# A change to a kernel

A Trainium2 kernel in raw Bass. Each change is traced through the code before it is run; then its result is given, and at the end why.

## The inputs

From the reference program:

~~~python
kernel_name = 'mk_gnn_preln_d1_gnn_r32_3cd6ac'
~~~

The reference program's inputs, by name, type and shape:

~~~text
x: float32 [50000, 512]
src: int32 [25000]
dst: int32 [25000]
edge_attr_20: float32 [25000, 20]
edge_attr_3: float32 [25000, 3]
edge_weight: float32 [25000]
L0_gnn_W_in2f_s: float32 [128, 128]
L0_gnn_W_in2f_v: float32 [128, 128]
L0_gnn_Wf1: float32 [20, 128]
L0_gnn_bf1: float32 [128]
L0_gnn_Wf2: float32 [128, 768]
L0_gnn_bf2: float32 [768]
L0_gnn_W1_s: float32 [256, 128]
L0_gnn_W1_v: float32 [256, 128]
L0_gnn_W2_s: float32 [128, 128]
L0_gnn_W2_v: float32 [128, 128]
~~~

## The kernel

This version passes the check below. Parts that the changes do not touch are left out, as marked.

~~~python
import math
from contextlib import ExitStack
import concourse.bass as bass
from concourse import mybir
F32 = mybir.dt.float32
I32 = mybir.dt.int32
BF16 = mybir.dt.bfloat16
ALU = mybir.AluOpType
ACT = mybir.ActivationFunctionType
P = 128
N_NODES = 50000
N_EDGES = 25000
D = 512
C = 128
N_RBF = 20
EPS = 1e-5
LOG2 = math.log(2.0)
Y0 = 1.0 / math.sqrt(4.0 * math.pi)
Y1_SCALE = math.sqrt(3.0 / (4.0 * math.pi))
RANK_TILES = -(-N_EDGES // P)
CHUNK = 7
N_CHUNKS = RANK_TILES // CHUNK
UNROLL = 4
UNITS = (4, 3)
LAG = 4
DIGIT = 256
HIGHS = N_NODES // DIGIT + 1
ACT_HIGHS = (1, 3, 5)
HIGH_SLOTS = 3
PAD_KEY = HIGHS * DIGIT - 1
ATTR = 4 + N_RBF
REC = 32
W_NODE, W_SOURCE, W_WEIGHT, W_VEC, W_RBF = 0, 1, 2, 3, 6
GROUP = 4
REAL = P - 1
N_GROUPS = -(-N_EDGES // (GROUP * REAL))
SORTED = RANK_TILES * P
PAD_ROWS = 11
N_ROWS = 1 + SORTED + PAD_ROWS * P
SKIP = 65536.0
SLOTS = 4
assert RANK_TILES % CHUNK == 0 and N_CHUNKS % UNROLL == 0 and N_GROUPS % SLOTS == 2
assert N_ROWS > GROUP * REAL * (N_GROUPS + 2) + 1
COPY_CHUNKS = 100
COPY_FIRST = 40
COPY_PER_CHUNK = 2
def at_least(eng, sem, value):
    if not (isinstance(value, int) and value <= 0):
        eng.wait_ge(sem, value)
def wait_apart(eng, sem, value, passed):
    eng.wait_ge(sem, value)
    eng.sem_inc(passed, 1)
def gnn_kernel(nc, x, src_cols, src_rows, dst_cols, attrs, w_in_s, w_in_v, wf1, bf1, wf2, bf2,
               w1_s, w1_v, w2_s, w2_v, out):
    table = nc.dram_tensor("records_by_node", [N_ROWS, REC], F32, kind="Internal").ap()
    ctx = ExitStack()
    with ctx:
        def sb(name, shape, dt=F32):
            return ctx.enter_context(nc.sbuf_tensor(name, shape, dt))
        def sem(name):
            return ctx.enter_context(nc.semaphore(name))
        ident = sb("ident", [P, P])
        ones_m = sb("ones_m", [P, P])
        after = sb("after", [P, P])
        before = sb("before", [P, UNITS[0] * P])
        iota_f = sb("iota_f", [P, DIGIT])
        iota_b = sb("iota_b", [P, DIGIT], BF16)
        iota_p = sb("iota_p", [P, 2])
        zeros_b = sb("zeros_b", [P, DIGIT], BF16)
# ... lines 70 to 73 left out
        def part(room, start, *dims, dt=F32):
            per = 2 if dt == BF16 else 1
            flat = room[:, start:start + math.prod(dims) // per]
            if dt != F32:
                flat = flat.bitcast(dt)
            if len(dims) == 1:
                return flat
            names = "abcd"[:len(dims)]
            return flat.rearrange(f"p ({' '.join(names)}) -> p {' '.join(names)}", **dict(zip(names, dims)))
        TILE_KEYS = CHUNK * P
        onehot_t = part(prod_room, 0, 2, 2, TILE_KEYS, dt=BF16)
        keyrow = part(prod_room, 2 * TILE_KEYS, 2, TILE_KEYS, dt=I32)
        junk_same = part(prod_room, 4 * TILE_KEYS, 2, UNITS[0] * P, dt=BF16)
        onehot = part(prod_room, 4 * TILE_KEYS + UNITS[0] * P, CHUNK, 2, DIGIT, dt=BF16)
# ... lines 88 to 90 left out
        junk_look = part(y_room, 10 * DIGIT, 2, DIGIT)
        hirow = part(y_room, 12 * DIGIT, TILE_KEYS, dt=I32)
        assert 12 * DIGIT + TILE_KEYS <= 2 * GROUP * D
        key_i = sb("key_i", [P, RANK_TILES], I32)
        dst_i = sb("dst_i", [P, RANK_TILES], I32)
        digit_i = sb("digit_i", [P, 2, RANK_TILES], I32)
        digits = sb("digits", [P, 4, RANK_TILES])
        dig = sb("dig", [P, 2, 4, CHUNK])
        minus_p = sb("minus_p", [P, 1])
        high_far = sb("high_far", [P, HIGH_SLOTS + 1, HIGHS], BF16)
        high_far_t = sb("high_far_t", [P, CHUNK * P], BF16)
        row_total = sb("row_total", [P, 2])
        row_base = sb("row_base", [P, 2])
        looked = sb("looked", [P, 2, CHUNK])
# ... lines 105 to 109 left out
        wraw = sb("wraw", [P, 8, C])
        wf2_raw = sb("wf2_raw", [P, 4 * C])
        w_t = sb("w_t", [P, 2, C])
# ... lines 113 to 130 left out
        scale = sb("scale", [P, 2, GROUP])
# ... lines 132 to 146 left out
        psum = [ctx.enter_context(nc.psum_tensor(f"bank{i}", [P, 512], F32)) for i in range(8)]
        FB = psum[0:4]
        b_sq, b_z, b_seg, b_s = psum[4:8]
        counts_ps, off_ps, look_ps = psum[0], psum[1], psum[2:6]
        S = {}
# ... lines 152 to 168 left out
        SORT_LOOPS = N_CHUNKS // UNROLL
        N_LOOPS = N_GROUPS // SLOTS
        def steps(eng, step, first):
            for s in range(first, SLOTS):
                step(s, s // SLOTS, s % SLOTS)
            with eng.Fori(1, N_LOOPS) as i:
                for k in range(SLOTS):
                    step(SLOTS * i + k, i, k)
            for s in range(SLOTS * N_LOOPS, N_GROUPS):
                step(s, N_LOOPS, s % SLOTS)
        def loads(i, k, ahead, per):
            return per * 16 * (i + (k + ahead) // SLOTS + 1)
# ... lines 181 to 197 left out
            def load_keys(c, h):
                sp.dma_start(keyrow[:, h, :], rows[:, bass.ds(c * TILE_KEYS, TILE_KEYS)].to_broadcast([P, TILE_KEYS])).then_inc(chunk_keys[h], 16)
            def load_recs(c, hh):
                sp.dma_start(recs[:, hh, :, 2:2 + ATTR], attr[:, bass.ds(c * CHUNK, CHUNK), :]).then_inc(chunk_recs[hh], 16)
# ... lines 202 to 208 left out
            def copy(c):
                sp.dma_start(o5[bass.ds(c * per, per), :], x5[bass.ds(c * per, per), :]).then_inc(S["copied"], 16)
            for c in range(COPY_FIRST):
                copy(c)
            def next_keys(c, hh):
                sp.wait_ge(S["same_made"], (c - 1) * CHUNK + 2)
                load_keys(c, hh % 2)
                for n in range(COPY_PER_CHUNK):
                    copy(c * COPY_PER_CHUNK + (COPY_FIRST + n - 2 * COPY_PER_CHUNK))
# ... lines 218 to 232 left out
            def load_rec(g, slot):
                src = bass.AP(table.tensor, g * (GROUP * REAL * REC), [[REC, P], [REAL * REC, GROUP], [1, REC + 1]])
                sp.dma_start(rec[:, slot, :, :], src).then_inc(rec_in[slot], 16)
# ... lines 236 to 249 left out
        def _(g):
# ... lines 251 to 277 left out
            def step(s, i, k):
                q = (k + 3) % SLOTS
                n = s + 3
                if n < N_GROUPS + 1 if isinstance(n, int) else True:
# ... lines 282 to 285 left out
                    wait_apart(g, S["idx_made"], 5 * n + 1, S["pool_passed"])
                    pool.tensor_scalar(idx_f[:, 1, :], idx_f[:, 0, :], 1.0, -SKIP, ALU.min, ALU.mult).then_inc(S["idx_made"], 1)
                    g.wait_ge(S["idx_made"], 5 * n + 2)
                    pool.tensor_tensor(idx_f[:, 2, :], idx_f[:, 1, :], node, ALU.add).then_inc(S["idx_made"], 1)
                    wait_apart(g, S["idx_made"], 5 * n + 3, S["pool_passed"])
                    pool.tensor_scalar(scat_i[:, q, :], idx_f[:, 2, :], SKIP, None, ALU.add).then_inc(S["idx_made"], 1)
                    wait_apart(g, S["idx_made"], 5 * n + 4, S["pool_passed"])
                    pool.memset(scat_i[0:1, q, :], int(SKIP)).then_inc(S["idx_made"], 1)
                    vec = rec[:, q, :, W_VEC:W_VEC + 3]
                    at_least(g, S["rsq_made"], 2 * n)
                    pool.tensor_tensor(sq[:], vec, vec, ALU.mult).then_inc(S["squares"], 1)
                    g.wait_ge(S["squares"], 3 * n + 1)
                    pool.tensor_tensor(sq_sum[:], sq[:, :, 0], sq[:, :, 1], ALU.add).then_inc(S["squares"], 1)
# ... lines 299 to 303 left out
                    for j in range(GROUP):
                        pool.indirect_dma_start(xg[:, q, j, :], None, x,
                                                bass.IndirectOffsetOnAxis(ap=rec[:, q, j, W_SOURCE:W_SOURCE + 1].bitcast(I32), axis=0),
                                                bounds_check=last_node, oob_is_err=False).then_inc(xg_in[q], 16)
                p = s + 2
                if not isinstance(p, int) or 0 <= p < N_GROUPS:
# ... lines 310 to 313 left out
                    for j in range(GROUP):
                        pool.indirect_dma_start(xs[:, z, j, :], None, x,
                                                bass.IndirectOffsetOnAxis(ap=scat_i[:, z, j:j + 1], axis=0),
                                                bounds_check=last_node, oob_is_err=False).then_inc(xs_in[z], 16)
                if not isinstance(p, int) or p < N_GROUPS:
                    g.wait_ge(S["rsq_made"], 2 * n + 2)
                    pool.tensor_tensor(newt[:, 0, :], rsq[:, 1, :], rsq[:, 1, :], ALU.mult).then_inc(S["newton"], 1)
                    g.wait_ge(S["newton"], 4 * n + 1)
                    pool.tensor_tensor(newt[:, 1, :], newt[:, 0, :], var[:], ALU.mult).then_inc(S["newton"], 1)
                    wait_apart(g, S["newton"], 4 * n + 2, S["pool_passed"])
                    pool.tensor_scalar(newt[:, 2, :], newt[:, 1, :], -0.5, 1.5, ALU.mult, ALU.add).then_inc(S["newton"], 1)
                    g.wait_ge(S["newton"], 4 * n + 3)
                    at_least(g, S["unit_made"], n)
                    pool.tensor_tensor(newt[:, 3, :], newt[:, 2, :], rsq[:, 1, :], ALU.mult).then_inc(S["newton"], 1)
                    g.wait_ge(S["newton"], 4 * n + 4)
                    at_least(g, S["y_made"], 4 * s)
                    pool.tensor_tensor(unit[:, q, :, :], rec[:, q, :, W_VEC:W_VEC + 3],
                                       newt[:, 3, 4:8].rearrange("p (g a) -> p g a", a=1).to_broadcast([P, GROUP, 3]),
                                       ALU.mult).then_inc(S["unit_made"], 1)
                    if not isinstance(p, int) or p >= 0:
                        z = (k + 2) % SLOTS
                        at_least(g, S["sel_done"], s + 1)
                        pool.tensor_tensor(scale[:, k % 2, :], newt[:, 3, 0:4], rec[:, z, :, W_WEIGHT], ALU.mult).then_inc(S["scale_made"], 1)
                        wait_apart(g, S["scale_made"], 2 * p + 1, S["pool_passed"])
                        pool.memset(scale[0:1, k % 2, :], 1.0).then_inc(S["scale_made"], 1)
                if not isinstance(s, int) or s >= 0:
                    g.wait_ge(S["s_added"], s + 1)
                    g.wait_ge(S["copied"], 16 * COPY_CHUNKS)
                    g.sem_inc(S["pool_passed"], 1)
                    for j in range(GROUP):
                        pool.indirect_dma_start(out, bass.IndirectOffsetOnAxis(ap=scat_i[:, k, j:j + 1], axis=0),
                                                xs[:, k, j, :], None, bounds_check=last_node, oob_is_err=False).then_inc(rows_out[k], 16)
            g.wait_ge(S["zeroed"], 2)
            steps(g, step, -3)
            g.wait_ge(xg_in[N_GROUPS % SLOTS], 16 * GROUP * (N_LOOPS + 1))
        @block.scalar
        def _(a):
            act = nc.scalar.activation
            root = 1.0 / math.sqrt(C)
            mix = 1.0 / math.sqrt(2 * C)
            nc.scalar.preload_act_table_set("natural_log_exp_and_others")
            a.wait_ge(S["weights_in"], 16 * 13)
            for n, (dst, src, factor) in enumerate((
                    (w_a, wraw[:, 0, :], root), (w_b, wraw[:, 1, :], root),
                    (m_a, wraw[:, 2, :], mix * Y0), (m_b, wraw[:, 3, :], mix * Y1_SCALE / math.sqrt(3.0)),
                    (w2_sb, wraw[:, 6, :], root))):
                act(dst[:], src, ACT.Copy, scale=factor).then_inc(S["weights_made"], 1)
            for v in range(2):
                for b in range(2):
                    cols = wf2_raw[:, 2 * C * v:2 * C * (v + 1)].rearrange("p (c a) -> p a c", a=2)[:, b, :]
                    act(wf2_sb[:, 2 * v + b, :], cols, ACT.Copy).then_inc(S["weights_made"], 1)
            a.wait_ge(S["weights_t"], 1)
            act(w_t[:], b_sq[:, 0:2 * C].rearrange("p (a c) -> p a c", a=2), ACT.Copy).then_inc(S["weights_tc"], 1)
            a.wait_ge(S["weights_u"], 1)
            act(u_c[:], b_z[:, 0:C], ACT.Copy, scale=mix * root * Y1_SCALE).then_inc(S["weights_made"], 1)
            act(u_d[:], b_z[:, C:2 * C], ACT.Copy, scale=mix * root * Y0).then_inc(S["weights_made"], 1)
            a.sem_inc(S["high_made"], HIGH_SLOTS)
            def highs(tiles, slots, h, n):
                for m, (j, slot) in enumerate(zip(tiles, slots)):
                    a.wait_ge(S["high_made"], n + m + 1)
                    act(high_far[:, slot, :], iota_b[:, 0:HIGHS], ACT.Abs, bias=dig[:, h, 3, j:j + 1]).then_inc(S["high_far_made"], 1)
                for m, (j, slot) in enumerate(zip(tiles, slots)):
                    a.wait_ge(S["high_far_made"], n + m + 1)
                    act(onehot[:, j, 0, 0:HIGHS], high_far[:, slot, :], ACT.Relu, scale=-1.0, bias=1.0).then_inc(S["high_made"], 1)
            with a.Fori(0, SORT_LOOPS) as i:
                for hh in range(UNROLL):
                    c = UNROLL * i + hh
                    a.wait_ge(S["dig_made"], c + 1)
                    a.wait_ge(S["onehots_free"], c * CHUNK + ACT_HIGHS[-1] + 1)
                    highs(ACT_HIGHS, range(HIGH_SLOTS), hh % 2, c * len(ACT_HIGHS))
            def upper_counts(c, e):
                a.wait_ge(S["counts_moved"], 2 * c + e + 1)
                a.wait_ge(S["looked_up"], c * CHUNK + (UNITS[0] - UNITS[1] if e == 0 else UNITS[0]))
                act(counts_sb[:, e, 0, :, :], counts_ps[:].rearrange("p (a b) -> p a b", a=2), ACT.Copy).then_inc(S["counts_upper"], 1)
            def chunks(i, first=False):
                for hh in range(UNROLL):
                    c = UNROLL * i + hh
                    h = hh % 2
                    n = N_CHUNKS * len(ACT_HIGHS) + c * CHUNK
                    a.wait_ge(S["dig_made"], N_CHUNKS + c + 1)
                    if not (first and hh == 0):
                        a.wait_ge(S["counts_moved"], 2 * c)
                    highs((0, 1), (0, 1), h, n)
                    upper_counts(c, 0)
                    highs((2, 3), (2, 3), h, n + 2)
                    a.wait_ge(S["hirow_made"], c + 1)
                    at_least(a, S["high_t_made"], c)
                    act(high_far_t[:], hirow, ACT.Abs, bias=minus_p[:]).then_inc(S["high_t_far"], 1)
                    if not (first and hh == 0):
                        a.wait_ge(S["counts_moved"], 2 * c + 1)
                    highs((4, 5), (0, 1), h, n + 4)
                    a.wait_ge(S["high_t_far"], c + 1)
                    act(onehot_t[:, h, 0, :], high_far_t[:], ACT.Relu, scale=-1.0, bias=1.0).then_inc(S["high_t_made"], 1)
                    upper_counts(c, 1)
                    highs((6,), (2,), h, n + 6)
            chunks(0, first=True)
            with a.Fori(1, SORT_LOOPS) as i:
                chunks(i)
            def t_copy(f, i):
                a.wait_ge(S["t_ready"], 5 * f + i + 1)
                at_least(a, S["j_ready"], 5 * f)
                act(h_t[:, i, :], FB[(3 + i) % 4][:], ACT.Copy).then_inc(S["t_copied"], 1)
            def w_copy(f, i):
                bank, bias = ((0, 0), (1, 2), (3, 1), (1, 3))[i]
                a.wait_ge(S["w_ready"], 4 * f + i + 1)
                at_least(a, S["prod_done"], 6 * f)
                act(w_sb[:, i, :], FB[bank][:], ACT.Identity, bias=bf2_sb[:, bias:bias + 1]).then_inc(S["w_copied"], 1)
            def sq_copy(b, k, j):
                a.wait_ge(S["sq_ready"], 4 * b + j + 1)
                act(y[:, k % 2, j, 0:C], b_sq[:, 0:C], ACT.Copy).then_inc(S["ys_made"], 1)
                act(zq[:, j % 2, :], b_sq[:, C:2 * C], ACT.Copy).then_inc(S["sq_copied"], 1)
            def s_copy(b, j):
                a.wait_ge(S["seg_ready"], 4 * b + j + 1)
                at_least(a, S["st_ready"], b)
                act(s_sb[:, j, :], b_seg[:, 0:C], ACT.Copy).then_inc(S["s_copied"], 1)
            def carry(t, par, j):
                a.wait_ge(S["v_added"], t + 1)
                a.wait_ge(S["y_made"], t + 2)
                a.wait_ge(S["ys_made"], t + 2)
                act(y[0:1, par, j, :], b_seg[0:1, :], ACT.Copy).then_inc(S["carried"], 1)
            def step(s, i, k):
                b, f, n = s, s + 1, s + 3
                known = isinstance(s, int)
                back, front, pre = (not known or s >= 0), (not known or 0 <= s + 1 < N_GROUPS), (not known or s + 2 < N_GROUPS)
                if front:
                    a.wait_ge(S["ft_ready"], f + 1)
                    at_least(a, S["h1_ready"], f)
                    act(ft_sb[:], FB[1][0:N_RBF, :], ACT.Copy).then_inc(S["ft_copied"], 1)
                if back:
                    sq_copy(b, k, 0)
                    carry(4 * b - 1, k % 2, 0)
                if front:
                    a.wait_ge(S["h1_ready"], f + 1)
                    at_least(a, S["f_exp"], f)
                    act(fa[:, 0, :], FB[2][:], ACT.Abs, bias=bf1_sb[:]).then_inc(S["f_abs"], 1)
                if back:
                    sq_copy(b, k, 1)
                if front:
                    at_least(a, S["sp_done"], f)
                    act(fr[:], FB[2][:], ACT.Relu, bias=bf1_sb[:]).then_inc(S["h1_read"], 1)
                    a.wait_ge(S["f_abs"], f + 1)
                    at_least(a, S["f_ln"], f)
                    act(fa[:, 1, :], fa[:, 0, :], ACT.Exp, scale=-1.0).then_inc(S["f_exp"], 1)
                if back:
                    s_copy(b, 0)
                if front:
                    t_copy(f, 0)
                    a.wait_ge(S["f_exp"], f + 1)
                    act(fa[:, 2, :], fa[:, 1, :], ACT.Ln, bias=1.0).then_inc(S["f_ln"], 1)
                if back:
                    carry(4 * b, k % 2, 1)
# ... lines 465 to 478 left out
                if pre:
                    at_least(a, S["var_made"], s + 3)
                    a.wait_ge(S["squares"], 3 * n + 3)
                    at_least(a, S["rsq_made"], 2 * n)
                    act(rsq[:, 0, :], var[:], ACT.Ln).then_inc(S["rsq_made"], 1)
                    a.wait_ge(S["rsq_made"], 2 * n + 1)
                    at_least(a, S["newton"], 4 * n)
                    act(rsq[:, 1, :], rsq[:, 0, :], ACT.Exp, scale=-0.5).then_inc(S["rsq_made"], 1)
                if front:
                    w_copy(f, 1)
# ... lines 489 to 493 left out
                if back:
                    s_copy(b, 3)
                    a.wait_ge(S["st_ready"], b + 1)
                    at_least(a, S["b_exp"], b)
                    act(ba[:, 0, :], b_s[:], ACT.Abs).then_inc(S["b_abs"], 1)
                    at_least(a, S["ssp_done"], b)
                    act(br[:], b_s[:], ACT.Relu).then_inc(S["st_read"], 1)
                if front:
                    w_copy(f, 3)
                if back:
                    a.wait_ge(S["b_abs"], b + 1)
                    at_least(a, S["b_ln"], b)
                    act(ba[:, 1, :], ba[:, 0, :], ACT.Exp, scale=-1.0).then_inc(S["b_exp"], 1)
                    a.wait_ge(S["b_exp"], b + 1)
                    act(ba[:, 2, :], ba[:, 1, :], ACT.Ln, bias=1.0).then_inc(S["b_ln"], 1)
            a.wait_ge(S["zeroed"], 2)
            a.wait_ge(S["carry_start"], 1)
            steps(a, step, -3)
        @block.tensor
        def _(pe):
            mm, tr = nc.tensor.matmul, nc.tensor.transpose
            pe.wait_ge(S["consts"], 7)
            pe.wait_ge(S["weights_in"], 16 * 13)
            tr(b_sq[:, 0:C], wraw[:, 4, :], ident[:])
            tr(b_sq[:, C:2 * C], wraw[:, 5, :], ident[:]).then_inc(S["weights_t"], 1)
            pe.wait_ge(S["weights_tc"], 1)
            mm(b_z[:, 0:C], w_t[:, 0, :], wraw[:, 7, :], start=True, stop=True)
            mm(b_z[:, C:2 * C], w_t[:, 1, :], wraw[:, 7, :], start=True, stop=True).then_inc(S["weights_u"], 1)
            def add_counts(slot):
                for c in range(2):
                    rows = min(HIGHS - P * c, P)
                    m = mm(counts_ps[0:rows, DIGIT * c:DIGIT * (c + 1)], onehot[:, slot, 0, P * c:P * c + rows], onehot[:, slot, 1, :],
                           start=False, stop=False, skip_group_check=True)
                return m
            pe.sem_inc(S["onehots_free"], CHUNK)
            pe.sem_inc(S["looked_up"], UNITS[0])
            mm(counts_ps[:, 0:DIGIT], zeros_b[:, 0:P], zeros_b[:], start=True, stop=False, skip_group_check=True)
            mm(counts_ps[:, DIGIT:2 * DIGIT], zeros_b[:, 0:P], zeros_b[:], start=False, stop=False, skip_group_check=True)
            with pe.Fori(0, N_CHUNKS) as i:
                for k in range(CHUNK):
                    pe.wait_ge(S["onehots_made"], i * CHUNK + k + 1)
                    if k in ACT_HIGHS:
                        pe.wait_ge(S["high_made"], i * len(ACT_HIGHS) + ACT_HIGHS.index(k) + HIGH_SLOTS + 1)
                    add_counts(k).then_inc(S["onehots_free"], 1)
            pe.wait_ge(S["totals_made"], 1)
            mm(off_ps[:, 0:1], after[:], row_total[:, 0:1], start=True, stop=True)
            mm(off_ps[:, 1:2], after[:], row_total[:, 1:2], start=True, stop=False)
            mm(off_ps[:, 1:2], ones_m[:], row_total[:, 0:1], start=False, stop=True).then_inc(S["offsets_made"], 1)
            pe.wait_ge(S["base_made"], 1)
            mm(counts_ps[:], ident[:], base.rearrange("p a b -> p (a b)"), start=True, stop=False, skip_group_check=True).then_inc(S["counts_moved"], 1)
            with pe.Fori(0, SORT_LOOPS) as i:
                for hh in range(UNROLL):
                    for e, start in enumerate((0, UNITS[0])):
                        tiles = range(start, start + UNITS[e])
                        pe.wait_ge(S["counts_split"], 2 * (UNROLL * i + hh) + e + 1)
                        for j in tiles:
                            pe.wait_ge(S["onehots_made"], RANK_TILES + (UNROLL * i + hh) * CHUNK + j + 1)
                            pe.wait_ge(S["high_made"], N_CHUNKS * len(ACT_HIGHS) + (UNROLL * i + hh) * CHUNK + j + HIGH_SLOTS + 1)
                            m = add_counts(j)
                        m.then_inc(S["counts_moved"], 1)
# ... lines 554 to 556 left out
                        for j in tiles:
                            k = hh * CHUNK + j
                            pe.wait_ge(S["look_free"], i * (UNROLL * CHUNK) + k + 1)
                            for c in range(2):
                                for bits in range(2):
# ... lines 562 to 565 left out
            def scalars_out(b):
                pe.wait_ge(S["ssp_done"], b + 1)
                pe.wait_ge(S["st_read"], b + 1)
                for j in range(GROUP):
                    m = mm(b_s[:, tile[j]], ssp_t[:, tile[j]], w2_sb[:], start=True, stop=True)
                m.then_inc(S["s2_ready"], 1)
            def step(s, i, k):
# ... lines 573 to 577 left out
                def t_item(n):
                    bank = FB[(3 + n) % 4]
                    for j in range(GROUP):
                        if n == 4:
                            src = gsum[:, fp, 2, j, :]
                        elif n == 0:
                            src = xg[:, q, j, 0:C]
                        else:
                            src = xg[:, q, j, C:D].rearrange("p (c i) -> p i c", i=3)[:, n - 1, :]
                        m = tr(bank[:, tile[j]], src, ident[:])
                    m.then_inc(S["t_ready"], 1)
                def w_item(n):
                    bank, col = ((0, 0), (1, 2), (3, 1), (1, 3))[n]
                    mm(FB[bank][:], wf2_sb[:, col, :], sp_t[:], start=True, stop=True).then_inc(S["w_ready"], 1)
                def j_item(bank, w, n):
                    mm(FB[bank][:], w[:], h_t[:, n, :], start=True, stop=True).then_inc(S["j_ready"], 1)
                def scalar_messages(j):
                    at_least(pe, S["sq_copied"], 4 * b + j)
                    mm(b_sq[:, 0:C], prod[:, bp, 0, tile[j]], m_a[:], start=True, stop=False)
                    mm(b_sq[:, 0:C], prod[:, bp, 2, tile[j]], m_b[:], start=False, stop=True)
                    mm(b_sq[:, C:2 * C], prod[:, bp, 1, tile[j]], u_c[:], start=True, stop=True).then_inc(S["sq_ready"], 1)
                def vector_messages(j):
                    at_least(pe, S["y_made"], 4 * b + j)
                    for c in range(3):
                        m = mm(b_z[:, c * C:(c + 1) * C], prod[:, bp, 3 + c, tile[j]], u_d[:], start=True, stop=True)
                    m.then_inc(S["z_ready"], 1)
                def segment(j):
                    pe.wait_ge(S["y_made"], 4 * b + j + 1)
                    pe.wait_ge(S["carried"], 4 * b + j + 1)
                    mm(b_seg[:], sel[:, bp, j, :], y[:, bp, j, :], start=True, stop=True).then_inc(S["seg_ready"], 1)
# ... lines 608 to 685 left out
            mm(b_seg[:, 0:DIGIT], zeros_b[:, 0:P], zeros_b[:], start=True, stop=True)
            mm(b_seg[:, DIGIT:2 * DIGIT], zeros_b[:, 0:P], zeros_b[:], start=True, stop=True).then_inc(S["carry_start"], 1)
            steps(pe, step, -1)
            scalars_out(N_GROUPS - 1)
        @block.vector
        def _(d):
            v = nc.vector
            d.sem_inc(S["look_free"], len(look_ps))
            d.sem_inc(S["same_made"], 2)
            d.wait_ge(S["keys_in"], 32)
            v.tensor_single_scalar(digit_i[:, 0, :], key_i[:], 8, ALU.arith_shift_right).then_inc(S["digits_made"], 1)
            v.tensor_single_scalar(digit_i[:, 1, :], key_i[:], DIGIT - 1, ALU.bitwise_and).then_inc(S["digits_made"], 1)
            d.wait_ge(S["iotas"], 2)
            v.tensor_copy(iota_b[:], iota_f[:]).then_inc(S["digits_made"], 1)
            v.tensor_copy(digits[:, 2, :], key_i[:]).then_inc(S["digits_made"], 1)
            d.wait_ge(S["digits_made"], 4)
            v.tensor_copy(digits[:, 0:2, :], digit_i[:]).then_inc(S["digits_made"], 1)
            v.tensor_scalar(minus_p[:], iota_p[:, 0:1], -1.0, None, ALU.mult).then_inc(S["digits_made"], 1)
            d.wait_ge(S["digits_made"], 5)
            v.tensor_scalar(digits[:, 3, :], digits[:, 0, :], -1.0, None, ALU.mult).then_inc(S["digits_made"], 1)
            d.wait_ge(S["digits_made"], 7)
            def onehots(h, j, high):
                if high:
                    v.tensor_scalar(onehot[:, j, 0, 0:HIGHS], iota_b[:, 0:HIGHS], dig[:, h, 0, j:j + 1], None, ALU.is_equal)
                v.tensor_scalar(onehot[:, j, 1, :], iota_b[:], dig[:, h, 1, j:j + 1], None, ALU.is_equal).then_inc(S["onehots_made"], 1)
            with d.Fori(0, SORT_LOOPS) as i:
                for hh in range(UNROLL):
                    c = UNROLL * i + hh
                    h = hh % 2
                    v.tensor_copy(dig[:, h, :, :], digits[:, :, bass.ds(c * CHUNK, CHUNK)]).then_inc(S["dig_made"], 1)
                    d.wait_ge(S["dig_made"], c + 1)
                    for j in range(CHUNK):
                        d.wait_ge(S["onehots_free"], c * CHUNK + j + 1)
                        onehots(h, j, j not in ACT_HIGHS)
            d.wait_ge(S["onehots_free"], RANK_TILES + CHUNK)
            v.tensor_copy(count.rearrange("p a b -> p (a b)"), counts_ps[:]).then_inc(S["hist_step"], 1)
            d.wait_ge(S["hist_step"], 1)
            d.wait_ge(S["consts"], 7)
            for c in range(2):
                v.tensor_tensor_scan(upto[:, c, :], before[:, 0:DIGIT], count[:, c, :], 0.0, ALU.mult, ALU.add).then_inc(S["hist_step"], 1)
            d.wait_ge(S["hist_step"], 3)
            v.tensor_copy(row_total[:], upto[:, :, DIGIT - 1]).then_inc(S["totals_made"], 1)
            d.wait_ge(S["totals_made"], 1)
            v.tensor_tensor(upto, upto, count, ALU.subtract).then_inc(S["hist_step"], 1)
            d.wait_ge(S["offsets_made"], 1)
            v.tensor_scalar(row_base[:], off_ps[:, 0:2], 1.0, None, ALU.add).then_inc(S["hist_step"], 1)
            d.wait_ge(S["hist_step"], 5)
            for c in range(2):
                m = v.tensor_scalar(base[:, c, :], upto[:, c, :], row_base[:, c:c + 1], None, ALU.add)
            m.then_inc(S["base_made"], 1)
            def look(bank, slot, h, j, t):
                d.wait_ge(S["looked_up"], t + 1 + UNITS[0])
                d.wait_ge(S["look_free"], t - 2 + len(look_ps) + 1)
                v.scalar_tensor_tensor(out=junk_look[:, slot, :], in0=iota_f[:], scalar=dig[:, h, 1, j:j + 1],
                                       in1=look_ps[bank][:, 0:DIGIT], op0=ALU.is_equal, op1=ALU.mult,
                                       accum_out=looked[:, h, j:j + 1]).then_inc(S["look_free"], 1)
            def places(c, hh):
                h = hh % 2
                d.wait_ge(S["look_free"], (c + 1) * CHUNK + len(look_ps))
                v.tensor_tensor(place[:], looked[:, h, :], same[:, h, :], ALU.add).then_inc(S["place_summed"], 1)
                d.wait_ge(S["place_summed"], c + 1)
                v.tensor_copy(place_i[:, hh, :], place[:]).then_inc(S["places_made"], 1)
            def chunks(i, first=False):
                for hh in range(UNROLL):
                    c = UNROLL * i + hh
                    h = hh % 2
                    v.tensor_copy(dig[:, h, :, :], digits[:, :, bass.ds(c * CHUNK, CHUNK)]).then_inc(S["dig_made"], 1)
                    d.wait_ge(chunk_keys[h], 16 * (2 * i + hh // 2 + 1))
                    at_least(d, S["high_t_far"], c)
                    v.tensor_single_scalar(hirow, keyrow[:, h, :], 8, ALU.arith_shift_right).then_inc(S["hirow_made"], 1)
                    d.wait_ge(chunk_recs[hh], 16 * i + 16)
                    v.tensor_copy(recs[:, hh, :, W_NODE], digits[:, 2, bass.ds(c * CHUNK, CHUNK)])
                    v.tensor_copy(recs[:, hh, :, W_SOURCE].bitcast(I32), dst_i[:, bass.ds(c * CHUNK, CHUNK)])
                    d.wait_ge(S["hirow_made"], c + 1)
                    d.wait_ge(S["dig_made"], N_CHUNKS + c + 1)
                    v.tensor_scalar(onehot_t[:, h, 1, :], hirow, iota_p[:, 1:2], None, ALU.is_equal).then_inc(S["onehot_t_made"], 1)
                    for j in range(CHUNK):
                        k = hh * CHUNK + j
                        t = c * CHUNK + j
                        e = int(j >= UNITS[0])
                        r = j - e * UNITS[0]
                        if r == 0 and not (first and hh == 0):
                            d.wait_ge(S["counts_moved"], 2 * c + e)
                        onehots(h, j, False)
                        d.wait_ge(S["same_made"], t + 1)
                        v.scalar_tensor_tensor(out=junk_same[:, k % 2, 0:(r + 1) * P], in0=keyrow[:, h, (j - r) * P:(j + 1) * P], scalar=dig[:, h, 2, j:j + 1],
                                               in1=before[:, (UNITS[0] - 1 - r) * P:UNITS[0] * P], op0=ALU.is_equal, op1=ALU.mult,
                                               accum_out=same[:, h, j:j + 1]).then_inc(S["same_made"], 1)
                        if not (first and k < LAG):
                            kk = (k - LAG) % (UNROLL * CHUNK)
                            look(kk % 4, kk % 2, (kk // CHUNK) % 2, kk % CHUNK, t - LAG)
                        if r == 0:
                            d.wait_ge(S["counts_upper"], 2 * c + e + 1)
                            v.tensor_tensor(counts_sb[:, e, 1, :, :], counts_ps[:].rearrange("p (a b) -> p a b", a=2),
                                            counts_sb[:, e, 0, :, :], ALU.subtract).then_inc(S["counts_split"], 1)
                        if j == LAG - 1 and not (first and hh == 0):
                            places(c - 1, (hh - 1) % UNROLL)
            chunks(0, first=True)
            with d.Fori(1, SORT_LOOPS) as i:
                chunks(i)
            for k in range(UNROLL * CHUNK - LAG, UNROLL * CHUNK):
                look(k % 4, k % 2, (k // CHUNK) % 2, k % CHUNK, RANK_TILES - UNROLL * CHUNK + k)
            places(N_CHUNKS - 1, UNROLL - 1)
            def add_scalars(b, slot):
                d.wait_ge(S["s2_ready"], b + 1)
                v.tensor_tensor(xs[:, slot, :, 0:C], b_s[:].rearrange("p (g c) -> p g c", g=GROUP), xs[:, slot, :, 0:C], ALU.add).then_inc(S["s_added"], 1)
            def step(s, i, k):
                b, f, p = s, s + 1, s + 2
# ... lines 794 to 799 left out
                def combine(j):
                    d.wait_ge(S["z_ready"], 4 * b + j + 1)
                    d.wait_ge(S["sq_copied"], 4 * b + j + 1)
                    for c in range(3):
                        m = v.scalar_tensor_tensor(out=y[:, bp, j, (c + 1) * C:(c + 2) * C], in0=zq[:, j % 2, :], scalar=unit[:, k, j, c:c + 1],
                                                   in1=b_z[:, c * C:(c + 1) * C], op0=ALU.mult, op1=ALU.add)
                    m.then_inc(S["y_made"], 1)
                def add_vectors(j):
                    if j == 0:
                        d.wait_ge(xs_in[k], loads(i, k, 0, GROUP))
                    d.wait_ge(S["s_copied"], 4 * b + j + 1)
                    xv = xs[:, k, j, C:D].rearrange("p (c i) -> p i c", i=3)
                    v.tensor_tensor(xv, b_seg[:, C:D].rearrange("p (i c) -> p i c", i=3), xv, ALU.add).then_inc(S["v_added"], 1)
                def product(n, bank, w):
                    v.tensor_tensor(prod[:, fp, n, :], FB[bank][:], w_sb[:, w, :], ALU.mult).then_inc(S["prod_done"], 1)
                def projected(c):
                    for j in range(GROUP):
                        if c == 2:
                            d.wait_ge(S["g_part"], 4 * p + j + 1)
                        v.scalar_tensor_tensor(out=gsum[:, bp, c, j, :], in0=hv[j][:, c, :], scalar=unit[:, z, j, c:c + 1],
                                               in1=gsum[:, bp, c - 1, j, :], op0=ALU.mult, op1=ALU.add).then_inc(S["pre_made"] if c == 2 else S["g_part"], 1)
                def statistics(slot, j):
                    v.bn_stats(stats[:, j, :], xg[:, slot, j, :]).then_inc(S["stats_made"], 1)
                def next_product(n, bank, w):
                    d.wait_ge(S["j_ready"], 5 * f + (1, 1, 2, 3, 4, 5)[n])
                    if n < 4:
                        d.wait_ge(S["w_copied"], 4 * f + n + 1)
                    product(n, bank, w)
                def selection(tiles):
                    for j in tiles:
                        v.tensor_scalar(sel[:, fp, j, :], FB[0][:, j * P:(j + 1) * P], rec[:, q, j, W_NODE:W_NODE + 1],
                                        scale[:, fp, j:j + 1], ALU.is_equal, ALU.mult).then_inc(S["sel_made"], 1)
                def normalise(tiles):
                    for j in tiles:
                        v.tensor_scalar(xg[:, z, j, :], xg[:, z, j, :], mv[:, j, 0:1], 0.0, ALU.subtract, ALU.max).then_inc(S["h_made"], 1)
# ... lines 835 to 913 left out
_OUTS = [((N_NODES, D), "float32")]
def kernel(**inputs):
# ... lines 916 to 931 left out
    for name, value in given.items():
        value = _np.ascontiguousarray(value)
        arrays[f"in_{name}_dram"] = value
        args.append(nc.dram_tensor(f"in_{name}_dram", value.shape, _mybir.dt.from_np(value.dtype), kind="ExternalInput").ap())
    for i, (shape, dtype) in enumerate(_OUTS):
        dt = _mybir.dt.from_np(_np.dtype(dtype))
        args.append(nc.dram_tensor(f"out_{i}_dram", shape, dt, kind="ExternalOutput").ap())
# ... lines 939 to 942 left out
~~~

## The check

Each version is built for the chip and then run in the instruction-level simulator with its race detector on. The run must end, and the outputs must be finite and agree with the reference within bounds. A version can fail by a data race, a semaphore race, a deadlock, NaN or inf, wrong values, a read of memory that it has not written, or a refusal by the build. The simulator fills memory that was never written with NaN and refuses most reads of bytes that still belong to an earlier tile.

## Change 1, to the kernel above

~~~diff
--- before.py
+++ after.py
@@ -42,8 +42,8 @@
 assert RANK_TILES % CHUNK == 0 and N_CHUNKS % UNROLL == 0 and N_GROUPS % SLOTS == 2
 assert N_ROWS > GROUP * REAL * (N_GROUPS + 2) + 1
 COPY_CHUNKS = 100
-COPY_FIRST = 40
-COPY_PER_CHUNK = 2
+COPY_FIRST = 22
+COPY_PER_CHUNK = 3
 def at_least(eng, sem, value):
     if not (isinstance(value, int) and value <= 0):
         eng.wait_ge(sem, value)
@@ -94,8 +94,8 @@
         key_i = sb("key_i", [P, RANK_TILES], I32)
         dst_i = sb("dst_i", [P, RANK_TILES], I32)
         digit_i = sb("digit_i", [P, 2, RANK_TILES], I32)
-        digits = sb("digits", [P, 4, RANK_TILES])
-        dig = sb("dig", [P, 2, 4, CHUNK])
+        digits = sb("digits", [P, 4, RANK_TILES + CHUNK])
+        dig = sb("dig", [P, UNROLL, 4, CHUNK])
         minus_p = sb("minus_p", [P, 1])
         high_far = sb("high_far", [P, HIGH_SLOTS + 1, HIGHS], BF16)
         high_far_t = sb("high_far_t", [P, CHUNK * P], BF16)
@@ -352,7 +352,24 @@
             root = 1.0 / math.sqrt(C)
             mix = 1.0 / math.sqrt(2 * C)
             nc.scalar.preload_act_table_set("natural_log_exp_and_others")
+            a.sem_inc(S["high_made"], HIGH_SLOTS)
+            def highs(tiles, slots, hh, n, free=None):
+                for m, (j, slot) in enumerate(zip(tiles, slots)):
+                    a.wait_ge(S["high_made"], n + m + 1)
+                    act(high_far[:, slot, :], iota_b[:, 0:HIGHS], ACT.Abs, bias=dig[:, hh, 3, j:j + 1]).then_inc(S["high_far_made"], 1)
+                for m, (j, slot) in enumerate(zip(tiles, slots)):
+                    if free is not None:
+                        a.wait_ge(S["onehots_free"], free + j + 1)
+                    a.wait_ge(S["high_far_made"], n + m + 1)
+                    act(onehot[:, j, 0, 0:HIGHS], high_far[:, slot, :], ACT.Relu, scale=-1.0, bias=1.0).then_inc(S["high_made"], 1)
+            with a.Fori(0, SORT_LOOPS) as i:
+                for hh in range(UNROLL):
+                    c = UNROLL * i + hh
+                    a.wait_ge(S["dig_made"], c + 1)
+                    highs(ACT_HIGHS, range(HIGH_SLOTS), hh, c * len(ACT_HIGHS), free=c * CHUNK)
             a.wait_ge(S["weights_in"], 16 * 13)
+            a.wait_ge(S["weights_t"], 1)
+            act(w_t[:], b_sq[:, 0:2 * C].rearrange("p (a c) -> p a c", a=2), ACT.Copy).then_inc(S["weights_tc"], 1)
             for n, (dst, src, factor) in enumerate((
                     (w_a, wraw[:, 0, :], root), (w_b, wraw[:, 1, :], root),
                     (m_a, wraw[:, 2, :], mix * Y0), (m_b, wraw[:, 3, :], mix * Y1_SCALE / math.sqrt(3.0)),
@@ -362,25 +379,9 @@
                 for b in range(2):
                     cols = wf2_raw[:, 2 * C * v:2 * C * (v + 1)].rearrange("p (c a) -> p a c", a=2)[:, b, :]
                     act(wf2_sb[:, 2 * v + b, :], cols, ACT.Copy).then_inc(S["weights_made"], 1)
-            a.wait_ge(S["weights_t"], 1)
-            act(w_t[:], b_sq[:, 0:2 * C].rearrange("p (a c) -> p a c", a=2), ACT.Copy).then_inc(S["weights_tc"], 1)
             a.wait_ge(S["weights_u"], 1)
             act(u_c[:], b_z[:, 0:C], ACT.Copy, scale=mix * root * Y1_SCALE).then_inc(S["weights_made"], 1)
             act(u_d[:], b_z[:, C:2 * C], ACT.Copy, scale=mix * root * Y0).then_inc(S["weights_made"], 1)
-            a.sem_inc(S["high_made"], HIGH_SLOTS)
-            def highs(tiles, slots, h, n):
-                for m, (j, slot) in enumerate(zip(tiles, slots)):
-                    a.wait_ge(S["high_made"], n + m + 1)
-                    act(high_far[:, slot, :], iota_b[:, 0:HIGHS], ACT.Abs, bias=dig[:, h, 3, j:j + 1]).then_inc(S["high_far_made"], 1)
-                for m, (j, slot) in enumerate(zip(tiles, slots)):
-                    a.wait_ge(S["high_far_made"], n + m + 1)
-                    act(onehot[:, j, 0, 0:HIGHS], high_far[:, slot, :], ACT.Relu, scale=-1.0, bias=1.0).then_inc(S["high_made"], 1)
-            with a.Fori(0, SORT_LOOPS) as i:
-                for hh in range(UNROLL):
-                    c = UNROLL * i + hh
-                    a.wait_ge(S["dig_made"], c + 1)
-                    a.wait_ge(S["onehots_free"], c * CHUNK + ACT_HIGHS[-1] + 1)
-                    highs(ACT_HIGHS, range(HIGH_SLOTS), hh % 2, c * len(ACT_HIGHS))
             def upper_counts(c, e):
                 a.wait_ge(S["counts_moved"], 2 * c + e + 1)
                 a.wait_ge(S["looked_up"], c * CHUNK + (UNITS[0] - UNITS[1] if e == 0 else UNITS[0]))
@@ -393,19 +394,19 @@
                     a.wait_ge(S["dig_made"], N_CHUNKS + c + 1)
                     if not (first and hh == 0):
                         a.wait_ge(S["counts_moved"], 2 * c)
-                    highs((0, 1), (0, 1), h, n)
+                    highs((0, 1), (0, 1), hh, n)
                     upper_counts(c, 0)
-                    highs((2, 3), (2, 3), h, n + 2)
+                    highs((2, 3), (2, 3), hh, n + 2)
                     a.wait_ge(S["hirow_made"], c + 1)
                     at_least(a, S["high_t_made"], c)
                     act(high_far_t[:], hirow, ACT.Abs, bias=minus_p[:]).then_inc(S["high_t_far"], 1)
                     if not (first and hh == 0):
                         a.wait_ge(S["counts_moved"], 2 * c + 1)
-                    highs((4, 5), (0, 1), h, n + 4)
+                    highs((4, 5), (0, 1), hh, n + 4)
                     a.wait_ge(S["high_t_far"], c + 1)
                     act(onehot_t[:, h, 0, :], high_far_t[:], ACT.Relu, scale=-1.0, bias=1.0).then_inc(S["high_t_made"], 1)
                     upper_counts(c, 1)
-                    highs((6,), (2,), h, n + 6)
+                    highs((6,), (2,), hh, n + 6)
             chunks(0, first=True)
             with a.Fori(1, SORT_LOOPS) as i:
                 chunks(i)
@@ -512,19 +513,13 @@
         @block.tensor
         def _(pe):
             mm, tr = nc.tensor.matmul, nc.tensor.transpose
-            pe.wait_ge(S["consts"], 7)
-            pe.wait_ge(S["weights_in"], 16 * 13)
-            tr(b_sq[:, 0:C], wraw[:, 4, :], ident[:])
-            tr(b_sq[:, C:2 * C], wraw[:, 5, :], ident[:]).then_inc(S["weights_t"], 1)
-            pe.wait_ge(S["weights_tc"], 1)
-            mm(b_z[:, 0:C], w_t[:, 0, :], wraw[:, 7, :], start=True, stop=True)
-            mm(b_z[:, C:2 * C], w_t[:, 1, :], wraw[:, 7, :], start=True, stop=True).then_inc(S["weights_u"], 1)
             def add_counts(slot):
                 for c in range(2):
                     rows = min(HIGHS - P * c, P)
                     m = mm(counts_ps[0:rows, DIGIT * c:DIGIT * (c + 1)], onehot[:, slot, 0, P * c:P * c + rows], onehot[:, slot, 1, :],
                            start=False, stop=False, skip_group_check=True)
                 return m
+            pe.wait_ge(S["consts"], 7)
             pe.sem_inc(S["onehots_free"], CHUNK)
             pe.sem_inc(S["looked_up"], UNITS[0])
             mm(counts_ps[:, 0:DIGIT], zeros_b[:, 0:P], zeros_b[:], start=True, stop=False, skip_group_check=True)
@@ -535,6 +530,12 @@
                     if k in ACT_HIGHS:
                         pe.wait_ge(S["high_made"], i * len(ACT_HIGHS) + ACT_HIGHS.index(k) + HIGH_SLOTS + 1)
                     add_counts(k).then_inc(S["onehots_free"], 1)
+            pe.wait_ge(S["weights_in"], 16 * 13)
+            tr(b_sq[:, 0:C], wraw[:, 4, :], ident[:])
+            tr(b_sq[:, C:2 * C], wraw[:, 5, :], ident[:]).then_inc(S["weights_t"], 1)
+            pe.wait_ge(S["weights_tc"], 1)
+            mm(b_z[:, 0:C], w_t[:, 0, :], wraw[:, 7, :], start=True, stop=True)
+            mm(b_z[:, C:2 * C], w_t[:, 1, :], wraw[:, 7, :], start=True, stop=True).then_inc(S["weights_u"], 1)
             pe.wait_ge(S["totals_made"], 1)
             mm(off_ps[:, 0:1], after[:], row_total[:, 0:1], start=True, stop=True)
             mm(off_ps[:, 1:2], after[:], row_total[:, 1:2], start=True, stop=False)
@@ -697,26 +698,30 @@
             v.tensor_single_scalar(digit_i[:, 1, :], key_i[:], DIGIT - 1, ALU.bitwise_and).then_inc(S["digits_made"], 1)
             d.wait_ge(S["iotas"], 2)
             v.tensor_copy(iota_b[:], iota_f[:]).then_inc(S["digits_made"], 1)
-            v.tensor_copy(digits[:, 2, :], key_i[:]).then_inc(S["digits_made"], 1)
+            v.tensor_copy(digits[:, 2, 0:RANK_TILES], key_i[:]).then_inc(S["digits_made"], 1)
             d.wait_ge(S["digits_made"], 4)
-            v.tensor_copy(digits[:, 0:2, :], digit_i[:]).then_inc(S["digits_made"], 1)
+            v.tensor_copy(digits[:, 0:2, 0:RANK_TILES], digit_i[:]).then_inc(S["digits_made"], 1)
             v.tensor_scalar(minus_p[:], iota_p[:, 0:1], -1.0, None, ALU.mult).then_inc(S["digits_made"], 1)
             d.wait_ge(S["digits_made"], 5)
-            v.tensor_scalar(digits[:, 3, :], digits[:, 0, :], -1.0, None, ALU.mult).then_inc(S["digits_made"], 1)
+            v.tensor_scalar(digits[:, 3, 0:RANK_TILES], digits[:, 0, 0:RANK_TILES], -1.0, None, ALU.mult).then_inc(S["digits_made"], 1)
             d.wait_ge(S["digits_made"], 7)
-            def onehots(h, j, high):
+            v.tensor_copy(digits[:, :, RANK_TILES:RANK_TILES + CHUNK], digits[:, :, 0:CHUNK]).then_inc(S["digits_made"], 1)
+            v.tensor_copy(dig[:, 0, :, :], digits[:, :, 0:CHUNK]).then_inc(S["dig_made"], 1)
+            d.wait_ge(S["digits_made"], 8)
+            def next_digits(c, hh):
+                v.tensor_copy(dig[:, (hh + 1) % UNROLL, :, :], digits[:, :, bass.ds((c + 1) * CHUNK, CHUNK)]).then_inc(S["dig_made"], 1)
+            def onehots(hh, j, high):
                 if high:
-                    v.tensor_scalar(onehot[:, j, 0, 0:HIGHS], iota_b[:, 0:HIGHS], dig[:, h, 0, j:j + 1], None, ALU.is_equal)
-                v.tensor_scalar(onehot[:, j, 1, :], iota_b[:], dig[:, h, 1, j:j + 1], None, ALU.is_equal).then_inc(S["onehots_made"], 1)
+                    v.tensor_scalar(onehot[:, j, 0, 0:HIGHS], iota_b[:, 0:HIGHS], dig[:, hh, 0, j:j + 1], None, ALU.is_equal)
+                v.tensor_scalar(onehot[:, j, 1, :], iota_b[:], dig[:, hh, 1, j:j + 1], None, ALU.is_equal).then_inc(S["onehots_made"], 1)
             with d.Fori(0, SORT_LOOPS) as i:
                 for hh in range(UNROLL):
                     c = UNROLL * i + hh
-                    h = hh % 2
-                    v.tensor_copy(dig[:, h, :, :], digits[:, :, bass.ds(c * CHUNK, CHUNK)]).then_inc(S["dig_made"], 1)
+                    next_digits(c, hh)
                     d.wait_ge(S["dig_made"], c + 1)
                     for j in range(CHUNK):
                         d.wait_ge(S["onehots_free"], c * CHUNK + j + 1)
-                        onehots(h, j, j not in ACT_HIGHS)
+                        onehots(hh, j, j not in ACT_HIGHS)
             d.wait_ge(S["onehots_free"], RANK_TILES + CHUNK)
             v.tensor_copy(count.rearrange("p a b -> p (a b)"), counts_ps[:]).then_inc(S["hist_step"], 1)
             d.wait_ge(S["hist_step"], 1)
@@ -733,12 +738,12 @@
             for c in range(2):
                 m = v.tensor_scalar(base[:, c, :], upto[:, c, :], row_base[:, c:c + 1], None, ALU.add)
             m.then_inc(S["base_made"], 1)
-            def look(bank, slot, h, j, t):
+            def look(bank, slot, hh, j, t):
                 d.wait_ge(S["looked_up"], t + 1 + UNITS[0])
                 d.wait_ge(S["look_free"], t - 2 + len(look_ps) + 1)
-                v.scalar_tensor_tensor(out=junk_look[:, slot, :], in0=iota_f[:], scalar=dig[:, h, 1, j:j + 1],
+                v.scalar_tensor_tensor(out=junk_look[:, slot, :], in0=iota_f[:], scalar=dig[:, hh, 1, j:j + 1],
                                        in1=look_ps[bank][:, 0:DIGIT], op0=ALU.is_equal, op1=ALU.mult,
-                                       accum_out=looked[:, h, j:j + 1]).then_inc(S["look_free"], 1)
+                                       accum_out=looked[:, hh % 2, j:j + 1]).then_inc(S["look_free"], 1)
             def places(c, hh):
                 h = hh % 2
                 d.wait_ge(S["look_free"], (c + 1) * CHUNK + len(look_ps))
@@ -749,7 +754,7 @@
                 for hh in range(UNROLL):
                     c = UNROLL * i + hh
                     h = hh % 2
-                    v.tensor_copy(dig[:, h, :, :], digits[:, :, bass.ds(c * CHUNK, CHUNK)]).then_inc(S["dig_made"], 1)
+                    next_digits(c, hh)
                     d.wait_ge(chunk_keys[h], 16 * (2 * i + hh // 2 + 1))
                     at_least(d, S["high_t_far"], c)
                     v.tensor_single_scalar(hirow, keyrow[:, h, :], 8, ALU.arith_shift_right).then_inc(S["hirow_made"], 1)
@@ -766,14 +771,14 @@
                         r = j - e * UNITS[0]
                         if r == 0 and not (first and hh == 0):
                             d.wait_ge(S["counts_moved"], 2 * c + e)
-                        onehots(h, j, False)
+                        onehots(hh, j, False)
                         d.wait_ge(S["same_made"], t + 1)
-                        v.scalar_tensor_tensor(out=junk_same[:, k % 2, 0:(r + 1) * P], in0=keyrow[:, h, (j - r) * P:(j + 1) * P], scalar=dig[:, h, 2, j:j + 1],
+                        v.scalar_tensor_tensor(out=junk_same[:, k % 2, 0:(r + 1) * P], in0=keyrow[:, h, (j - r) * P:(j + 1) * P], scalar=dig[:, hh, 2, j:j + 1],
                                                in1=before[:, (UNITS[0] - 1 - r) * P:UNITS[0] * P], op0=ALU.is_equal, op1=ALU.mult,
                                                accum_out=same[:, h, j:j + 1]).then_inc(S["same_made"], 1)
                         if not (first and k < LAG):
                             kk = (k - LAG) % (UNROLL * CHUNK)
-                            look(kk % 4, kk % 2, (kk // CHUNK) % 2, kk % CHUNK, t - LAG)
+                            look(kk % 4, kk % 2, kk // CHUNK, kk % CHUNK, t - LAG)
                         if r == 0:
                             d.wait_ge(S["counts_upper"], 2 * c + e + 1)
                             v.tensor_tensor(counts_sb[:, e, 1, :, :], counts_ps[:].rearrange("p (a b) -> p a b", a=2),
@@ -784,7 +789,7 @@
             with d.Fori(1, SORT_LOOPS) as i:
                 chunks(i)
             for k in range(UNROLL * CHUNK - LAG, UNROLL * CHUNK):
-                look(k % 4, k % 2, (k // CHUNK) % 2, k % CHUNK, RANK_TILES - UNROLL * CHUNK + k)
+                look(k % 4, k % 2, k // CHUNK, k % CHUNK, RANK_TILES - UNROLL * CHUNK + k)
             places(N_CHUNKS - 1, UNROLL - 1)
             def add_scalars(b, slot):
                 d.wait_ge(S["s2_ready"], b + 1)
~~~

### Trace

1. Hunks in order.
 - `COPY_FIRST` 40 to 22, `COPY_PER_CHUNK` 2 to 3: indices of the x to out copies on the SP queue, semaphore `copied`.
 - `digits` widened to 203 columns, `dig` from 2 slots to `UNROLL` = 4.
 - Scalar: `sem_inc(high_made, 3)`, `highs` and the first sort loop move ahead of the weight work. `highs` takes the slot `hh` and an optional per-tile `onehots_free` wait. `w_t` is made before the other copies.
 - Scalar second pass: `highs` uses `hh`.
 - Tensor: the weight transposes and products (banks 4 and 5) move after the histogram loop.
 - Vector: ranges 0:`RANK_TILES`, seven wrap-around columns, `dig` slot 0 filled beforehand, `next_digits` fills one chunk ahead. `look` and the junk operations use the four slots.

2. Copies. `RANK_TILES` = 196, `N_CHUNKS` = 28, `SORT_LOOPS` = 7. `next_keys` copies index `c * 3 + (22 + n - 6)`. At c=2 that is 22, 23, 24, which follows directly on `range(COPY_FIRST)`. At c=27 it is 97, 98, 99. With c=2..27 the total is 22 + 78 = 100, as `g.wait_ge(S["copied"], 16 * COPY_CHUNKS)` needs. The old numbers give 40 + 52 = 92, so eight more must have come from the calling code, which is left out. A tail computed from the constants would now be empty. The printed lines show no gap.

3. Are the wider digits written before they are read? `digits_made` counts shift 1, mask 2, `iota_b` 3, row 2 4, rows 0:2 5, `minus_p` 6, row 3 7. After `wait_ge(digits_made, 7)` all four rows of columns 0..195 exist. The copy into 196:203 reads 0:7, with no overlap. `wait_ge(digits_made, 8)` precedes every `next_digits`, the only reader of 196:203. The last read is `(27+1)*7` = 196 to 203, exactly the width. `dig` slot 0 reads 0:7 after the same wait at 7. Shapes are [P,4,7] on both sides. The growth is 336 bytes per partition.

4. `dig_made` counts. The fill gives 1. `next_digits(c)` gives c+2 and puts chunk c+1 in slot `(hh+1)%4`. Vector waits `c + 1` before using slot hh: c=0 needs 1 (the fill), c=1 needs 2 (from `next_digits(0)`), c=27 needs 28. Pass one ends at 29 with chunk 0's digits in slot 0 again. Pass two waits `N_CHUNKS + c + 1`: 29 at c=0, 30 at c=1, 56 at c=27. Each names the copy that wrote the slot. The Trainium skill's Vector page warns that a scalar pointer read just after its write is stale without a semaphore. These waits cover that.

5. Can `next_digits(c)` overwrite digits that Scalar still reads? It replaces chunk c-3. In pass one Vector has passed `onehots_free >= (c-1)*7+7` = 7c. Less the initial 7, Tensor has finished through chunk c-2. Tensor waited on `high_made` for those tiles, so Scalar's Abs reads of chunk c-3 are over. At c=27 the write of slot 0 replaces chunk 24, and 25 is finished. In pass two, at the start of c, Vector has passed `counts_moved >= 2*(c-1)+1`, which with the base matmul's 1 means chunk c-2 is complete. At c=0 it has passed `onehots_free` at 203. `look` reads at most one chunk back: for k<4, kk=24..27 and `kk // CHUNK` is 3, while slot 1 is being filled. `looked[:, hh % 2]` matches `h` in `places`.

6. Pass-one Scalar. Abs for chunk c waits `high_made >= 3c+m+1`, so with the initial 3 the previous Relu on that slot is done. The Relu for tile j waits `onehots_free >= 7c+j+1`. At c=0 this is 2, 4, 6 against 7. At c=1, j=1 it is 9 = 7+2, so Tensor has finished tile 1 of chunk 0, the reader of that buffer. Same for j=5 at c=27: 195 = 7 + 188. `iota_b` is complete because `dig_made` comes after Vector's wait on `digits_made` 7.

7. The early signal is the suspicious place. `dig_made` now reaches 29 at the start of Vector's chunk 27 in pass one. Formerly it came only after the histogram. Scalar's `chunks(0, first=True)` at hh=0 skips the `counts_moved` wait and its `highs` passes no `free`. May the Relu into `onehot[:, 0, 0]` land while Tensor still reads chunk 27? Before `chunks(0)` Scalar executes `a.wait_ge(S["weights_t"], 1)` and `a.wait_ge(S["weights_u"], 1)`. Both increments now sit on Tensor instructions after the whole histogram loop. The Trainium skill's TensorE page says matmuls complete in program order, so `weights_t` implies all 196 tile reads are done. Vector's own writes to those slots preceded Tensor's through `onehots_made`. That closes it for tiles 0 to 6.

8. Did the old signal guard anything else? Scalar now writes `onehot` while Vector works on `count`, `upto` and `base`. Their definitions are in left-out lines (88 to 90); `junk_look` starting at `10 * DIGIT` of `y_room` leaves room for them there, while `onehot` is in `prod_room`. `counts_sb` is written only after `counts_moved` 1, which follows the base matmul. `hirow` is read after `hirow_made`. The `high_far` slots: Abs 0 waits for 85, meaning Relu 82, the last of slot 0. Slot 1 waits for 86, meaning Relu 83.

9. Later chunks: scalar writes of slots 0..3 wait `counts_moved` 2c, which is the value after chunk c-1's first unit. Slots 4..6 wait 2c+1. `onehot_t[:, h, 0]` waits `hirow_made` c+1, behind Vector's looks of chunk c-2. None leaned on `dig_made`.

10. Banks. `b_sq` is bank 4, `b_z` bank 5, both also in `look_ps`. The weight writes come before any look. Vector reads banks 0 and 1 meanwhile. Scalar reads bank 4 before `weights_tc`, on which Tensor waits. Its bank 5 reads (`u_c`, `u_d`) precede the second-pass `high_made` and `counts_upper` on Scalar's FIFO. Tensor waits on `high_made` and `counts_split` before the looks. The zero regions of banks 4 and 5 do not touch bank 0's open group.

11. Deadlock? Scalar's loop needs Vector's digits and Tensor's initial 7. Tensor needs `consts`, then both makers. After the loop Tensor needs `weights_in` and `weights_tc`; Scalar, finished with pass one, waits `weights_t`, then supplies `weights_tc`. Vector waits on `offsets_made`, after that exchange. No cycle. The increment total of `weights_made` stays 11.

12. Forecast: a pass. The riskiest access is the first second-pass Relu into `onehot[:, 0, 0]` after the early `dig_made` 29. It is closed by `a.wait_ge(S["weights_t"], 1)` with the transposes moved behind the histogram. What remains is the left-out copy tail and the room layout.

Verdict before the run: it passes the check (chance of passing: 88 in 100).

### Result

The version passed the check.

## Why change 1 passed

A near version read memory that it had not written, or went out of bounds:

~~~text
RuntimeError: Attempt to read data for sbuf tensor zeros_b (id: 13) accessed memory that's uninitialized
~~~

From that version to this one (the hunks that bear on the fault; 10 others are left out):

~~~diff
--- before.py
+++ after.py
@@ -520,4 +520,5 @@
                            start=False, stop=False, skip_group_check=True)
                 return m
+            pe.wait_ge(S["consts"], 7)
             pe.sem_inc(S["onehots_free"], CHUNK)
             pe.sem_inc(S["looked_up"], UNITS[0])
@@ -530,5 +531,4 @@
                         pe.wait_ge(S["high_made"], i * len(ACT_HIGHS) + ACT_HIGHS.index(k) + HIGH_SLOTS + 1)
                     add_counts(k).then_inc(S["onehots_free"], 1)
-            pe.wait_ge(S["consts"], 7)
             pe.wait_ge(S["weights_in"], 16 * 13)
             tr(b_sq[:, 0:C], wraw[:, 4, :], ident[:])
~~~

The change moves Tensor's weight transposes and products behind the histogram loop, and the waits that stood in front of them could have moved too. The most fragile one is `pe.wait_ge(S["consts"], 7)`. It guards `ident` for the transposes and also the first reads of `zeros_b`, in `mm(counts_ps[:, 0:DIGIT], zeros_b[:, 0:P], zeros_b[:], start=True, ...)` and the matmul after it. In the kernel before the change this wait opened the Tensor block and so covered both.

The near version had the wait behind the loop, next to `pe.wait_ge(S["weights_in"], 16 * 13)`. Nothing printed then held the two seeding matmuls until `zeros_b` was filled, and the message names exactly that tensor as uninitialized. The version here has the wait before `pe.sem_inc(S["onehots_free"], CHUNK)`, ahead of both reads. The line that fills `zeros_b` is not printed; that it counts towards `consts` is likely, from the message and the pass.

The rule is in the code and the message: a wait that covers several readers must stay ahead of the earliest. The Trainium skill's architecture page supports it, since engines run independently and meet only through semaphores. The early `dig_made` signal is held separately by `a.wait_ge(S["weights_t"], 1)`, whose increment now follows the histogram.

On a chip. No chip run of this version is shown, and a pass in the simulator leaves that open.

The trace in hindsight. Step 7 decided the forecast: it found that `dig_made` reaches 29 early and closed it with `weights_t`, incremented after all 196 tiles. The gap is the risk the near version showed. Step 11 says "Tensor needs `consts`", but only for deadlock; no step asks who fills `zeros_b` before the first seeding matmul or notes that the `consts` wait stays ahead of it. Step 2 inferred eight further copies from left-out lines and step 8 inferred the layout of `count`, `upto` and `base`; the pass shows, for the simulator only, that neither the copy count nor the layout broke this version; it does not show the left-out lines.

To carry over. When a block is moved later on an engine and its waits are split from it, list every remaining earlier instruction that each wait also covered, including the operands of seeding matmuls, and check that the wait still comes before the first of them.
